# A change to a kernel

A Trainium2 kernel in Tile. Each change is traced through the code before it is run; then its result is given, and at the end why.

## The inputs

From the reference program:

~~~python
kernel_name = 'mk_prb_d2_jaxref_r4_e6f30c'
~~~

The reference program's inputs, by name, type and shape:

~~~text
L0_attn_x: float32 [8, 512, 256]
L0_attn_Wq: float32 [256, 1024]
L0_attn_bq: float32 [1024]
L0_attn_Wk: float32 [256, 1024]
L0_attn_bk: float32 [1024]
L0_attn_Wv: float32 [256, 1024]
L0_attn_bv: float32 [1024]
L0_attn_Wo: float32 [1024, 256]
L0_attn_bo: float32 [256]
L0_ffn_weight_int8: int8 [256, 256]
L0_ffn_weight_scale: float32 [256, 1]
L0_ffn_bias: float32 [256]
L1_attn_compare_left: float32 [256, 64]
L1_attn_compare_right: float32 [256, 64]
L1_attn_threshold: float32 [1]
L1_attn_gate_bias: float32 [1]
L1_ffn_W_r: float32 [256, 256]
L1_ffn_W_k: float32 [256, 256]
L1_ffn_W_v: float32 [256, 256]
L1_ffn_mu_r: float32 [256]
L1_ffn_mu_k: float32 [256]
~~~

## The kernel

This version passes the check below.

~~~python
from contextlib import ExitStack
import concourse.bass as bass
import concourse.tile as tile
from concourse import mybir
from concourse.masks import make_causal_mask, make_identity
from concourse._compat import with_exitstack
F32 = mybir.dt.float32
BF16 = mybir.dt.bfloat16
I8 = mybir.dt.int8
AF = mybir.ActivationFunctionType
ALU = mybir.AluOpType
AX = mybir.AxisListType
PSUM = bass.MemoryType.PSUM
P = 128
B, S, D = 8, 512, 256
H, L = 16, 64
NT = S // P
NK = D // P
NG = H // 4
NP = H // 2
KC = 64
WARM = 13
LN_EPS = 1e-5
Q_EPS = 1e-5
MASKED = -8e9
BIG = 3.0e38
Q = 32
NH = NP // 4
UNITS = ((15,), (14, 0), (13, 1), (12, 2), (11, 3), (10, 4), (9, 5), (8, 6), (7,))
RUNS = (UNITS[0:2], UNITS[2:4], UNITS[4:6], UNITS[6:8], UNITS[8:9])
PLACE = {i: n for n, i in enumerate(i for us in UNITS for i in us)}
BIAS = 2 * S
TURNS = BIAS + 3 * NP
ROUND = 12582912.0
@with_exitstack
def two_layers(
    ctx: ExitStack, tc, x, turns, Wq, Wk, Wv, Wo, w8, rows, sides, second, gates, out,
):
    nc = tc.nc
    const = ctx.enter_context(tc.tile_pool(name="const", bufs=1))
    big = ctx.enter_context(tc.tile_pool(name="big", bufs=2))
    small = ctx.enter_context(tc.tile_pool(name="small", bufs=8))
    xpool = ctx.enter_context(tc.tile_pool(name="xpool", bufs=1))
    far = ctx.enter_context(tc.tile_pool(name="far", bufs=1, space=bass.MemoryType.DRAM))
    ps = ctx.enter_context(tc.tile_pool(name="ps", bufs=8, space=PSUM))
    def bank(name):
        return ps.tile([P, S], F32, tag="b", name=name)
    def whole(name, columns=S):
        t = big.tile([P, NK * (S + 1)], F32, tag="big", name=name)
        return t[:, : NK * columns].rearrange("p (k n) -> p k n", k=NK)
    def tokens(b):
        return x[b].rearrange("(t p) c -> p t c", p=P)
    def output_tile(name):
        return xpool.tile([P, NT, D], F32, tag="x1", name=name, bufs=3)
    x1_far = [far.tile([P, NT * D], F32, name=f"x1f_{b}") for b in range(B - 1)]
    xn_far = [far.tile([P, NK * S], F32, name=f"xnf_{b}") for b in range(B)]
    def load_x(b, parts=1):
        t = xpool.tile([P, NT, D], F32, tag="x", name=f"x_{b}")
        for h in range(parts):
            rows = slice(h * NT // parts, (h + 1) * NT // parts)
            nc.sync.dma_start(t[:, rows, :], tokens(b)[:, rows, :])
        return t
    cs = const.tile([P, TURNS], F32, name="cs")
    wqkv = [const.tile([P, NG, NK, 4 * L], F32, name=f"w{n}") for n in "qkv"]
    def load_group(which, g, n=1):
        nc.sync.dma_start(wqkv[which][:, g : g + n], (Wq, Wk, Wv)[which][:, g : g + n])
    x_next = [load_x(0, 2)]
    load_group(0, 0)
    load_group(1, 0)
    nc.sync.dma_start(cs, turns)
    load_group(0, 1)
    load_group(1, 1)
    load_group(2, 0, 2)
    ident = const.tile([P, P], F32, name="ident")
    make_identity(nc, ident)
    warm = bank("warm")
    for _ in range(WARM):
        nc.tensor.matmul(warm[:, :P], ident, ident, start=True, stop=True)
    cmask = const.tile([P, S], F32, name="cmask")
    nc.gpsimd.memset(cmask, 0.0)
    for j in range(4):
        own = cmask[j * Q : j * Q + Q, S - Q :]
        nc.gpsimd.affine_select(
            out=own, in_=own, compare_op=ALU.is_ge, fill=MASKED, base=0,
            pattern=[[-1, Q]], channel_multiplier=1,
        )
    mhalf = const.tile([P, NT], F32, name="mhalf")
    nc.gpsimd.memset(mhalf, -0.5)
    crl = const.tile([P, NK, 2 * KC], F32, name="crl")
    w2 = wqkv[1].rearrange("p g k n -> p (g k n)")[:, : 3 * NK * D].rearrange(
        "p (j k n) -> p j k n", j=3, k=NK
    )
    gs = const.tile([P, 2 * NK + 2], F32, name="gs")
    nmus = const.tile([P, 2 * NK], F32, name="nmus")
    tg = gs[:, 2 * NK :]
    w8b = const.tile([P, NK, D], BF16, name="w8b")
    rw = const.tile([P, 3, D], F32, name="rw")
    bob = rw[:, 1, :]
    xs = const.tile([P, 2], F32, name="xs")
    def load_second():
        nc.scalar.dma_start(crl, sides.rearrange("(k p) n -> p k n", p=P))
        nc.scalar.dma_start(gs, gates)
    def spread_second():
        nc.vector.tensor_scalar(crl[:, :, :KC], crl[:, :, :KC], 1.0 / D**0.5, None, ALU.mult)
        nc.vector.tensor_scalar(nmus, gs[:, : 2 * NK], -1.0, 1.0, ALU.mult, ALU.add)
    def statistics(src, name, parts=1):
        st = small.tile([P, NT, 6], F32, tag="st", name=f"st_{name}", bufs=2)
        mv = small.tile([P, NT, 2], F32, tag="mv", name=f"mv_{name}", bufs=2)
        ve = small.tile([P, NT], F32, tag="ve", name=f"ve_{name}", bufs=2)
        rstd = small.tile([P, NT], F32, tag="rstd", name=f"rstd_{name}", bufs=2)
        for h in range(parts):
            rows = slice(h * NT // parts, (h + 1) * NT // parts)
            for t in range(NT)[rows]:
                nc.vector.bn_stats(st[:, t, :], src[:, t, :])
            for t in range(NT)[rows]:
                nc.vector.bn_aggr(mv[:, t, :], st[:, t, :])
            nc.vector.tensor_scalar(ve[:, rows], mv[:, rows, 1], LN_EPS, None, ALU.add)
            nc.gpsimd.tensor_tensor(rstd[:, rows], ve[:, rows], mhalf[:, rows], ALU.pow)
        return mv, rstd
    def normalise(src, dst, stats):
        mv, rstd = stats
        for t in range(NT):
            nc.vector.tensor_scalar(
                dst[:, t, :], src[:, t, :], mv[:, t, 0:1], rstd[:, t : t + 1],
                ALU.subtract, ALU.mult,
            )
    x1s = {}
    def fetch_output(b, dst):
        x1s[b] = dst
        nc.sync.dma_start(dst.rearrange("p t n -> p (t n)"), x1_far[b])
    def fetch_input(b, r):
        nc.sync.dma_start(r.rearrange("p a n -> p (a n)"), xn_far[b])
        return r
    def quantise(b, r, xq):
        r = r.rearrange("p a n -> p (a n)")
        xq_ = xq.rearrange("p k n -> p (k n)")
        nc.gpsimd.tensor_scalar(r, r, xs[:, 1:2], ROUND, ALU.mult, ALU.add)
        nc.gpsimd.tensor_scalar(xq_, r, -ROUND, -128.0, ALU.add, ALU.max)
        nc.gpsimd.tensor_scalar(xq_, xq_, 127.0, 127.0, ALU.min, ALU.min)
    def clip(r, xq):
        r = r.rearrange("p a n -> p (a n)")
        xq_ = xq.rearrange("p k n -> p (k n)")
        nc.vector.tensor_scalar(xq_, r, -ROUND, -128.0, ALU.add, ALU.max)
        nc.vector.tensor_scalar(xq_, xq_, 127.0, 127.0, ALU.min, ALU.min)
    def add_quantised(b, half, xq, u):
        rows = slice(2 * half, 2 * half + 2)
        acc = bank(f"acc_{b}_{half}").rearrange("p (j n) -> p j n", j=2)
        for j in range(2):
            tok = bass.ts(2 * half + j, P)
            for k in range(NK):
                nc.tensor.matmul(
                    acc[:, j, :], xq[:, k, tok], w8b[:, k, :], start=(k == 0), stop=(k == NK - 1)
                )
        u = u.rearrange("p (j n) -> p j n", j=2)
        for j in range(2):
            nc.vector.scalar_tensor_tensor(
                u[:, j, :], acc[:, j, :], xs[:, 0:1], rw[:, 0, :], ALU.mult, ALU.mult
            )
        nc.gpsimd.tensor_tensor(x1s[b][:, rows, :], x1s[b][:, rows, :], u, ALU.add)
    xns, xts, mixed, lr, pcs, sums = {}, {}, {}, {}, {}, {}
    def norm(b, dst):
        xns[b] = dst
        stats = statistics(x1s[b], f"b{b}")
        return lambda: normalise(x1s[b], dst, stats)
    def turn_input(b, dst):
        nc.vector.memset(dst[:, :, 0:1], 0.0)
        for k in range(NK):
            pb = bank(f"pyt_{b}_{k}")
            for t in range(NT):
                nc.tensor.transpose(
                    pb[:, bass.ts(t, P)], xns[b][:, t, bass.ts(k, P)], ident
                )
            nc.scalar.copy(dst[:, k, 1:], pb)
        xts[b] = dst
    def sides_of(b, one, two):
        pb = bank(f"plr_{b}")
        for k in range(NK):
            nc.tensor.matmul(
                pb, crl[:, k, :], xts[b][:, k, 1:], start=(k == 0), stop=(k == NK - 1)
            )
        nc.scalar.copy(one, pb)
        nc.sync.dma_start(two[:KC, :], one[KC:, :])
        nc.sync.dma_start(two[KC:, :], one[:KC, :])
        lr[b] = one, two
    first_sides = wqkv[0].rearrange("p g k n -> p (g k n)")[:, : 2 * S].rearrange(
        "p (t s) -> p t s", t=2
    )
    with ExitStack() as c0:
        c0.enter_context(tc.manual_schedule())
        def pool(name, bufs, **kw):
            return c0.enter_context(tc.tile_pool(name=name, bufs=bufs, **kw))
        work = pool("work", 1)
        qk = pool("qk", 4)
        prob = pool("prob", 4)
        attp = pool("att", 4)
        away = pool("away", 2, space=bass.MemoryType.DRAM)
        def line(name):
            return work.tile([P, S], F32, tag="w", name=name, bufs=2)
        wo = work.tile([P, NP, D], F32, name="wo")
        rest = {}
        def load_rest():
            rest[0] = work.tile([P, NK, D // 4], mybir.dt.int32, tag="xq", name="w8i")
            for dst, src in (
                (wo, Wo.rearrange("(c p) n -> p c n", p=P)),
                (rest[0], w8.rearrange("(k p) n -> p k n", p=P)),
                (rw, rows.to_broadcast([P, 3 * D]).rearrange("p (r n) -> p r n", r=3)),
            ):
                nc.scalar.dma_start(dst, src)
        def spread_rest():
            nc.vector.tensor_copy(w8b, rest.pop(0).bitcast(I8))
            nc.gpsimd.tensor_tensor(bob, bob, rw[:, 2, :], ALU.add)
        xnT = {}
        amax = work.tile([P, B], F32, name="amax")
        normed, seen = {}, {}
        def look_at(b):
            xt = x_next.pop(0)
            seen[b] = xt, statistics(xt, f"a{b}", parts=2 if b == 0 else 1)
        def prepare(b):
            xt, stats = seen.pop(b)
            normalise(xt, xt, stats)
            normed[b] = xt
            nc.vector.tensor_reduce(
                amax[:, b : b + 1], xt, AX.XY, ALU.max, apply_absolute_value=True
            )
        def transpose_x(b):
            xn = normed.pop(b)
            xnT[b] = whole(f"xnT_{b}")
            for k in range(NK):
                pb = bank(f"pxt_{b}_{k}")
                for t in range(NT):
                    nc.tensor.transpose(
                        pb[:, bass.ts(t, P)], xn[:, t, bass.ts(k, P)], ident
                    )
                nc.scalar.copy(xnT[b][:, k, :], pb)
            nc.sync.dma_start(xn_far[b], xnT[b].rearrange("p k n -> p (k n)"))
        spread = {}
        def greatest():
            m = small.tile([P, 1], F32, tag="m", name="m", bufs=1)
            nc.vector.tensor_reduce(m, amax, AX.X, ALU.max)
            spread[0] = line("mm")[:, :P]
            nc.vector.tensor_copy(spread[0], m.to_broadcast([P, P]))
        def scale_of_x():
            pb = bank("pmax")
            nc.tensor.transpose(pb[:, :P], spread.pop(0), ident)
            g = small.tile([P, 1], F32, tag="g", name="g", bufs=1)
            nc.vector.tensor_reduce(g, pb[:, :P], AX.X, ALU.max)
            nc.vector.tensor_scalar(xs[:, 0:1], g, 1.0 / 127.0, Q_EPS, ALU.mult, ALU.max)
            nc.vector.reciprocal(xs[:, 1:2], xs[:, 0:1])
        atts = {}
        def fetch(b):
            x1s[b] = output_tile(f"x1_{b}")
            nc.sync.dma_start(x1s[b], tokens(b))
        def add_biases(b):
            for t in range(NT):
                nc.gpsimd.tensor_tensor(x1s[b][:, t, :], x1s[b][:, t, :], bob, ALU.add)
        products = {}
        def output_product(at, half):
            pw = bank(f"pw_{at}_{half}").rearrange("p (j n) -> p j n", j=2)
            for j in range(2):
                tok = bass.ts(2 * half + j, P)
                for p in range(4):
                    nc.tensor.matmul(
                        pw[:, j, :], atts[at, p][:, tok], wo[:, 4 * (at % NH) + p, :],
                        start=(p == 0), stop=(p == 3),
                    )
            products[at, half] = pw
        def add_output(at, half):
            b, g = divmod(at, NH)
            rows = slice(2 * half, 2 * half + 2)
            nc.vector.tensor_tensor(
                x1s[b][:, rows, :], products.pop((at, half)), x1s[b][:, rows, :], ALU.add
            )
            if g == NH - 1 and half == 1 and b < B - 1:
                nc.sync.dma_start(x1_far[b], x1s[b].rearrange("p t n -> p (t n)"))
        def finish(at):
            for half in range(2):
                output_product(at, half)
                add_output(at, half)
        heads_of, vs = {}, {}
        evicted, stores = {}, {}
        def project_qk(at, which):
            b, g = divmod(at, NG)
            w = wqkv[which]
            l, y = (
                work.tile([P, 2, S], F32, tag=tag, name=f"{tag}_{at}_{which}", bufs=2) for tag in "ly"
            )
            for t in range(2):
                pb = bank(f"pq_{at}_{which}_{t}")
                for k in range(NK):
                    nc.tensor.matmul(
                        pb, w[:, g, k, bass.ts(t, P)], xnT[b][:, k, :],
                        start=(k == 0), stop=(k == NK - 1),
                    )
                bias = BIAS + which * NP + 2 * g + t
                nc.scalar.activation(l[:, t, :], pb, AF.Identity, bias=cs[:, bias : bias + 1])
            for n in range(4):
                nc.sync.dma_start(y[bass.ts(n ^ 1, Q)], l[bass.ts(n, Q)])
            evicted[at, which] = l, y
        def turn_qk(at, which):
            l, y = evicted.pop((at, which))
            h = qk.tile([P, 2, S], F32, tag=f"h{which}", name=f"h_{at}_{which}")
            for dst, src, table in ((h, l, cs[:, :S]), (y, y, cs[:, S : 2 * S])):
                nc.vector.tensor_tensor(
                    dst, src, table[:, None, :].to_broadcast([P, 2, S]), ALU.mult
                )
            nc.gpsimd.tensor_tensor(h, h, y, ALU.add)
            heads_of[at, which] = h
        def project_v(at):
            b, g = divmod(at, NH)
            stores[at] = away.tile([4, P, NT * P], F32, tag="v", name=f"va_{at}")
            for half in range(2):
                v = work.tile([P, 4, 2, P], F32, tag="v", name=f"v_{at}_{half}", bufs=2)
                for j in range(2):
                    pb = bank(f"pv_{at}_{half}_{j}")
                    for k in range(NK):
                        nc.tensor.matmul(
                            pb.rearrange("p (g n) -> p g n", g=2),
                            xnT[b][:, k, bass.ts(2 * half + j, P)],
                            wqkv[2][:, 2 * g : 2 * g + 2, k, :],
                            start=(k == 0), stop=(k == NK - 1),
                        )
                    nc.scalar.copy(v[:, :, j, :], pb.rearrange("p (r n) -> p r n", r=4))
                nc.sync.dma_start(
                    stores[at][:, :, half * 2 * P : half * 2 * P + 2 * P].rearrange("r p n -> p r n"),
                    v.rearrange("p r t n -> p r (t n)"),
                )
        def load_v(at):
            there = stores.pop(at)
            vs[at] = work.tile([P, 4, NT, P], F32, tag="vr", name=f"vr_{at}")
            for j in range(4):
                nc.sync.dma_start(
                    vs[at][j * Q : j * Q + Q].rearrange("p c t n -> p c (t n)"),
                    there[j].rearrange("(c k) n -> k c n", c=4),
                )
        scored, chances, turned, sums_of, weighed = {}, {}, {}, {}, {}
        def scores(at, run):
            for us in RUNS[run]:
                banks = [bank(f"sc_{at}_{us[0]}_{e}") for e in range(2)]
                col = 0
                for i in us:
                    n = Q * (i + 1)
                    scored[at, i] = [b[:, col : col + n] for b in banks]
                    for j in range(4):
                        q, k = (heads_of[2 * at + j // 2, which] for which in range(2))
                        for e in range(2):
                            rows = slice(e * L, e * L + L)
                            nc.tensor.matmul(
                                scored[at, i][e][j * Q : j * Q + Q, :],
                                q[rows, j % 2, bass.ts(i, Q)], k[rows, j % 2, :n],
                                start=True, stop=True,
                            )
                    col += n
        def soften(at, run):
            if at not in sums_of:
                sums_of[at] = [
                    small.tile([P, 2 * len(PLACE)], F32, tag=f"{n}16", name=f"{n}_{at}", bufs=2)
                    for n in ("nm", "sm", "rs")
                ]
            nm, sm, _ = sums_of[at]
            for us in RUNS[run]:
                if (at, run) == (last, 0):
                    p = qk.tile([P, 2, S], F32, tag="h0", name=f"p_{at}_{us[0]}")
                else:
                    p = prob.tile([P, 2, S], F32, tag="p", name=f"p_{at}_{us[0]}")
                col = 0
                for i in us:
                    n = Q * (i + 1)
                    chances[at, i] = p[:, :, col : col + n]
                    for e, sc in enumerate(scored.pop((at, i))):
                        c = 2 * PLACE[i] + e
                        nc.vector.tensor_tensor_reduce(
                            p[:, e, col : col + n], sc, cmask[:, S - n :], -1.0 / L**0.5, BIG,
                            ALU.add, ALU.min, nm[:, c : c + 1],
                        )
                        nc.scalar.activation(
                            p[:, e, col : col + n], p[:, e, col : col + n], AF.Exp,
                            bias=nm[:, c : c + 1], scale=-1.0, accum_out=sm[:, c : c + 1],
                        )
                    col += n
        def divide(at, run):
            _, sm, rs = sums_of[at]
            for us in RUNS[run]:
                first = 2 * PLACE[us[0]]
                which = slice(first, first + 2 * len(us))
                nc.vector.reciprocal(rs[:, which], sm[:, which])
                for i in us:
                    for e in range(2):
                        c = 2 * PLACE[i] + e
                        p = chances[at, i][:, e, :]
                        nc.gpsimd.tensor_scalar(p, p, rs[:, c : c + 1], 1.0, ALU.mult, ALU.mult)
        def pitch(c):
            return NT * 4 - 4 * c - 1
        def turn(at, run):
            if at not in turned:
                turned[at] = [
                    prob.tile([P, 2, 4 * pitch(c) + 1, Q], F32, tag=f"t{c}", name=f"t_{at}_{c}", bufs=1)
                    for c in range(NT)
                ]
            for i in (i for us in RUNS[run] for i in us):
                p = chances.pop((at, i))
                for c in range(i // 4 + 1):
                    n = min(4, i + 1 - 4 * c)
                    at_ = i - 4 * c
                    nc.vector.transpose(
                        turned[at][c][:, :, at_ : at_ + (n - 1) * pitch(c) + 1 : pitch(c), :],
                        p[:, :, c * P : c * P + n * Q].rearrange("p e (c n) -> p e c n", n=Q),
                    )
        def weigh(at):
            t = turned.pop(at)
            banks = [bank(f"av_{at}_{j}") for j in range(4)]
            for i in range(S // Q):
                c, m = divmod(i, 4)
                for j in range(4):
                    rows = slice(j * Q, j * Q + Q)
                    for e in range(2):
                        nc.tensor.matmul(
                            banks[j][e * L : e * L + L, i * Q :],
                            vs[at][rows, m, c, bass.ts(e, L)],
                            t[c][rows, e, m * pitch(c) + m : m * pitch(c) + NT * 4 - 4 * c, :],
                            start=(i == 0), stop=(i == S // Q - 1),
                        )
            weighed[at] = banks
        def keep_weighed(at):
            g = at % NH
            for j, av in enumerate(weighed.pop(at)):
                atts[at, j] = attp.tile([P, S], F32, tag="att", name=f"att_{at}_{j}")
                bv = BIAS + 2 * NP + 4 * g + j
                nc.scalar.activation(atts[at, j], av, AF.Identity, bias=cs[:, bv : bv + 1])
        cuts = {}
        def cut(pool_, shape, tag, n, length=NT * D):
            t = pool_.tile(shape, F32, tag=tag, name=f"cut_{tag}", bufs=1)
            axes = " ".join("abcd"[: len(shape) - 1])
            t = t.rearrange(f"p {axes} -> p ({axes})")
            cuts[tag] = [t[:, k * length : (k + 1) * length] for k in range(n)]
        def by_tokens(t):
            return t.rearrange("p (t n) -> p t n", t=NT)
        late = {}
        def fetch_late(b):
            if b < B - 1:
                tag, k = {2: ("vr", 0), 3: ("vr", 1), 4: ("t1", 0), 5: ("t1", 1), 6: ("t2", 0)}[b]
                fetch_output(b, by_tokens(cuts[tag][k]))
            if b > 2:
                late[b] = fetch_input(b, cuts["wo"][b % 2].rearrange("p (k n) -> p k n", k=NK))
        def round_late(b):
            r = late[b].rearrange("p a n -> p (a n)")
            nc.gpsimd.tensor_scalar(r, r, xs[:, 1:2], ROUND, ALU.mult, ALU.add)
        def clip_late(b):
            xq = work.tile([P, NK, S], BF16, tag="xq", name=f"xq_{b}")
            clip(late.pop(b), xq)
            return xq
        def complete(b, xq):
            for half in range(2):
                add_quantised(b, half, xq, line(f"u_{b}_{half}"))
        def mix_before(b, s):
            mx = work.tile([P, NK, S], F32, tag="yl"[s], name=f"mix_{b}_{s}", bufs=2)
            for k in range(NK):
                nc.scalar.activation(
                    mx[:, k, :], xts[b][:, k, :S], AF.Copy,
                    scale=nmus[:, s * NK + k : s * NK + k + 1],
                )
            mixed[b, s] = mx
        def mix_own(b, s):
            mx = mixed[b, s]
            for k in range(NK):
                nc.vector.scalar_tensor_tensor(
                    mx[:, k, :], xts[b][:, k, 1:], gs[:, s * NK + k : s * NK + k + 1], mx[:, k, :],
                    ALU.mult, ALU.add,
                )
        def compare(b):
            one, two = lr.pop(b)
            es = [qk.tile([P, 2, S], F32, tag="h0", name=f"e_{b}_{n}") for n in range(2)]
            nm = small.tile([P, NT], F32, tag="nm4", name=f"nm4_{b}", bufs=2)
            nb = small.tile([P, NT], F32, tag="nb4", name=f"nb4_{b}", bufs=2)
            sm = small.tile([P, NT], F32, tag="sm4", name=f"sm4_{b}", bufs=2)
            rs = small.tile([P, NT], F32, tag="rs4", name=f"rs4_{b}", bufs=2)
            cs_ = [bank(f"c_{b}_{i}") for i in range(NT)]
            for i in range(NT):
                left, right = (one, two) if i % 2 == 0 else (two, one)
                rows = slice(i % 2 * KC, i % 2 * KC + KC)
                nc.tensor.matmul(
                    cs_[i], left[rows, bass.ts(i, P)], right[rows, :], start=True, stop=True
                )
            for i, c in enumerate(cs_):
                nc.vector.tensor_reduce(nm[:, i : i + 1], c, AX.X, ALU.max, negate=True)
                if i % 2:
                    two_ = slice(i - 1, i + 1)
                    nc.vector.tensor_scalar(
                        nb[:, two_], nm[:, two_], tg[:, 1:2], tg[:, 1:2], ALU.subtract, ALU.add
                    )
            for i, c in enumerate(cs_):
                e = es[i // 2][:, i % 2, :]
                nc.scalar.activation(
                    e, c, AF.Exp, bias=nb[:, i : i + 1], accum_out=sm[:, i : i + 1]
                )
                nc.vector.scalar_tensor_tensor(
                    e, c, tg[:, 0:1], e, ALU.is_gt, ALU.mult
                )
            nc.vector.reciprocal(rs, sm)
            pcs[b], sums[b] = es, rs
        def key(b):
            xk = mixed.pop((b, 1))
            kk = prob.tile([P, NK, S], F32, tag="p", name=f"kk_{b}")
            for m in range(NK):
                pb = bank(f"pk_{b}_{m}")
                for k in range(NK):
                    nc.tensor.matmul(
                        pb, w2[:, 1, k, bass.ts(m, P)], xk[:, k, :],
                        start=(k == 0), stop=(k == NK - 1),
                    )
                nc.scalar.activation(kk[:, m, :], pb, AF.Relu)
                nc.gpsimd.tensor_tensor(kk[:, m, :], kk[:, m, :], kk[:, m, :], ALU.mult)
            return kk
        def gate(b):
            xr = mixed.pop((b, 0))
            r = prob.tile([P, NT, D], F32, tag="p", name=f"gate_{b}")
            for half in range(2):
                pb = bank(f"pg_{b}_{half}").rearrange("p (j n) -> p j n", j=2)
                for j in range(2):
                    for k in range(NK):
                        nc.tensor.matmul(
                            pb[:, j, :], xr[:, k, bass.ts(2 * half + j, P)], w2[:, 0, k, :],
                            start=(k == 0), stop=(k == NK - 1),
                        )
                nc.scalar.activation(r[:, 2 * half : 2 * half + 2, :], pb, AF.Sigmoid)
            return r
        def value(b, half, r, kk):
            rows = slice(2 * half, 2 * half + 2)
            pb = bank(f"pvv_{b}_{half}").rearrange("p (j n) -> p j n", j=2)
            for j in range(2):
                for k in range(NK):
                    nc.tensor.matmul(
                        pb[:, j, :], kk[:, k, bass.ts(2 * half + j, P)], w2[:, 2, k, :],
                        start=(k == 0), stop=(k == NK - 1),
                    )
            nc.vector.tensor_tensor(r[:, rows, :], pb, r[:, rows, :], ALU.mult)
            nc.gpsimd.tensor_tensor(r[:, rows, :], r[:, rows, :], x1s[b][:, rows, :], ALU.add)
        def turn_chances(b):
            es = pcs.pop(b)
            pt = [qk.tile([P, 2, NT, P], F32, tag="h1", name=f"ptc_{b}_{n}") for n in range(2)]
            for i in range(NT):
                tr = bank(f"trc_{b}_{i}").rearrange("p (m n) -> p m n", m=NT)
                for m in range(NT):
                    nc.tensor.transpose(tr[:, m, :], es[i // 2][:, i % 2, bass.ts(m, P)], ident)
                if i % 2 == 0:
                    nc.scalar.copy(pt[i // 2][:, i % 2], tr)
                else:
                    nc.vector.tensor_copy(pt[i // 2][:, i % 2], tr)
            return pt
        def end(b, ats, pt, r, y):
            rs, xn = sums[b], xns[b]
            for at in ats:
                po = bank(f"po_{b}_{at}").rearrange("p (j n) -> p j n", j=2)
                for j in range(2):
                    for m in range(NT):
                        nc.tensor.matmul(
                            po[:, j, :], pt[at // 2][:, j, m, :], xn[:, m, :],
                            start=(m == 0), stop=(m == NT - 1),
                        )
                for j in range(2):
                    i = at + j
                    nc.vector.scalar_tensor_tensor(
                        y[:, i, :], po[:, j, :], rs[:, i : i + 1], r[:, i, :],
                        ALU.mult, ALU.add,
                    )
                    if b == B - 1:
                        nc.sync.dma_start(out[b].rearrange("(t p) c -> p t c", p=P)[:, i, :], y[:, i, :])
                if b < B - 1:
                    nc.sync.dma_start(
                        out[b].rearrange("(t p) c -> p t c", p=P)[:, at : at + 2, :], y[:, at : at + 2, :]
                    )
        last = B * NH - 1
        def project(at, which):
            for half in range(2):
                project_qk(2 * at + half, which)
        look_at(0)
        prepare(0)
        transpose_x(0)
        project_qk(0, 0)
        project_qk(0, 1)
        turn_qk(0, 0)
        project_qk(1, 0)
        turn_qk(0, 1)
        x_next.append(load_x(1))
        project_qk(1, 1)
        for which in (1, 0, 2):
            load_group(which, 2, 2)
        turn_qk(1, 0)
        project_v(0)
        turn_qk(1, 1)
        look_at(1)
        prepare(1)
        project_qk(2, 1)
        project_qk(2, 0)
        scores(0, 0)
        soften(0, 0)
        turn_qk(2, 1)
        divide(0, 0)
        project_qk(3, 1)
        load_v(0)
        load_rest()
        load_second()
        turn_qk(2, 0)
        project_qk(3, 0)
        scores(0, 1)
        soften(0, 1)
        turn(0, 0)
        divide(0, 1)
        for at in range(last):
            b, g = divmod(at, NH)
            two = at + 2 <= last
            if at >= 1:
                if g == 0 and b < B - 1:
                    fetch(b)
                if at in (last - 3, last - 2):
                    s_ = at - last + 3
                    fetch_output(s_, output_tile(f"x1e_{s_}"))
                    xnl = fetch_input(s_, work.tile([P, NK, S], F32, tag="xnl", name=f"xnl_{s_}"))
                scores(at, 0)
                turn(at - 1, 4)
                soften(at, 0)
                if at == last - 3:
                    scale_of_x()
                weigh(at - 1)
                keep_weighed(at - 1)
                turn_qk(2 * at + 2, 1)
                load_v(at)
                divide(at, 0)
                turn_qk(2 * at + 3, 1)
                if at == last - 2:
                    first_norm = norm(0, xpool.tile([P, NT, D], F32, tag="x", name="yn_0"))
                scores(at, 1)
                soften(at, 1)
                turn(at, 0)
            if g == 1 and b + 2 < B:
                look_at(b + 2)
            if at >= 1:
                divide(at, 1)
                project(at + 1, 0)
            elif at == 0:
                project_v(1)
            if at in (last - 3, last - 2):
                xq = work.tile([P, NK, S], BF16, tag="xq", name=f"xq_{s_}")
                quantise(s_, xnl, xq)
            if at == 0:
                turn_qk(3, 1)
            scores(at, 2)
            soften(at, 2)
            if at >= 1:
                turn_qk(2 * at + 2, 0)
            turn(at, 1)
            divide(at, 2)
            if g == 1 and b + 2 < B:
                prepare(b + 2)
            if at == last - 1:
                turn_qk(2 * at + 3, 0)
            if at >= 1:
                project_v(at + 1)
            else:
                transpose_x(1)
                x_next.append(load_x(2))
            if at == last - 1:
                break
            scores(at, 3)
            soften(at, 3)
            turn_qk(2 * at + 3, 0)
            turn(at, 2)
            divide(at, 3)
            if g == 0 and 1 <= b < B - 1:
                transpose_x(b + 1)
                if b + 2 < B:
                    x_next.append(load_x(b + 2))
            if at in (last - 3, last - 2):
                for half in range(2):
                    add_quantised(s_, half, xq, line(f"u_{s_}_{half}"))
            if 1 <= at < last - 1:
                finish(at - 1)
            if at == last - 2:
                first_norm()
            scores(at, 4)
            soften(at, 4)
            turn(at, 3)
            if two:
                project(at + 2, 1)
            divide(at, 4)
            if at == 0:
                spread_rest()
                spread_second()
                fetch(0)
            if g == 0 and b < B - 1:
                add_biases(b)
            if at == last - 4:
                greatest()
        at = last
        scores(at - 1, 3)
        soften(at - 1, 3)
        nc.sync.dma_start(w2, second.rearrange("j (k p) n -> p j k n", p=P))
        turn(at - 1, 2)
        divide(at - 1, 3)
        scores(at - 1, 4)
        soften(at - 1, 4)
        output_product(at - 2, 0)
        scores(at, 0)
        soften(at, 0)
        add_output(at - 2, 0)
        divide(at - 1, 4)
        output_product(at - 2, 1)
        turn_input(0, whole("yt_0", S + 1))
        for s in (1, 0):
            mix_before(0, s)
        turn(at - 1, 3)
        turn(at - 1, 4)
        add_output(at - 2, 1)
        fetch(B - 1)
        late[2] = fetch_input(2, work.tile([P, NK, S], F32, tag="xnl", name="xnl_2"))
        divide(at, 0)
        scores(at, 1)
        soften(at, 1)
        weigh(at - 1)
        for s in (1, 0):
            mix_own(0, s)
        stats_1 = statistics(x1s[1], "b1")
        divide(at, 1)
        keep_weighed(at - 1)
        load_v(at)
        add_biases(B - 1)
        turn(at, 0)
        scores(at, 2)
        soften(at, 2)
        sides_of(0, first_sides[:, 0, :], first_sides[:, 1, :])
        turn(at, 1)
        divide(at, 2)
        scores(at, 3)
        soften(at, 3)
        for half in range(2):
            output_product(at - 1, half)
        turn(at, 2)
        divide(at, 3)
        for half in range(2):
            add_output(at - 1, half)
        scores(at, 4)
        soften(at, 4)
        turn(at, 3)
        divide(at, 4)
        kk = key(0)
        turn(at, 4)
        r = gate(0)
        round_late(2)
        weigh(at)
        xq = clip_late(2)
        keep_weighed(at)
        cut(work, [P, 4, NT, P], "vr", 2)
        fetch_late(2)
        cut(prob, [P, 2, 4 * pitch(0) + 1, Q], "t0", 3)
        xns[1] = by_tokens(cuts["t0"][1])
        normalise(x1s[1], xns[1], stats_1)
        for half in range(2):
            value(0, half, r, kk)
        compare(0)
        finish(at)
        for b in range(B):
            if b == 0:
                cut(prob, [P, 2, 4 * pitch(1) + 1, Q], "t1", 2)
                cut(prob, [P, 2, 4 * pitch(2) + 1, Q], "t2", 1)
                cut(work, [P, NP, D], "wo", 2)
            if b + 3 < B:
                fetch_late(b + 3)
            if b > 0:
                compare(b)
                kk = key(b)
            if b + 1 < B:
                turn_input(b + 1, whole(f"yt_{b + 1}", S + 1))
            if b > 0 and b + 2 < B:
                xq = clip_late(b + 2)
            if b == 0:
                pt = turn_chances(b)
            elif b + 1 < B:
                mix_before(b + 1, 1)
                mix_own(b + 1, 1)
            if b > 0:
                r = gate(b)
            if b + 1 < B:
                sides_of(
                    b + 1, *(attp.tile([P, S], F32, tag="att", name=f"lr_{b + 1}_{n}") for n in range(2))
                )
            if b == 0:
                mix_before(1, 1)
                mix_own(1, 1)
            if b + 1 < B:
                mix_before(b + 1, 0)
            if b > 0:
                for half in range(2):
                    value(b, half, r, kk)
            if b + 3 < B:
                round_late(b + 3)
            if b > 0:
                pt = turn_chances(b)
            if b + 2 < B:
                complete(b + 2, xq)
            if b + 1 < B:
                mix_own(b + 1, 0)
            y = work.tile([P, NT, D], F32, tag="v", name=f"y_{b}", bufs=2)
            end(b, (0,), pt, r, y)
            if b + 2 < B:
                normal = norm(b + 2, by_tokens(cuts["t0"][(b + 2) % 3]))
            end(b, (2,), pt, r, y)
            if b + 2 < B:
                normal()
def _layouts(i):
    import numpy as np
    def groups(a):
        return np.asarray(a).reshape(NK, P, NG, 4 * L).transpose(1, 2, 0, 3)
    def heads(a, n):
        return np.asarray(a).reshape(n, H, L // 2, 2).transpose(0, 1, 3, 2).reshape(n, H * L)
    def cols(a):
        return np.asarray(a).reshape(-1, P).T
    def side(names, axis):
        return np.concatenate([np.asarray(i[n]) for n in names], axis=axis)
    angle = np.arange(S, dtype=np.float32)[None, :] * (
        np.float32(1.0)
        / np.float32(10000.0) ** (np.float32(2.0) * np.arange(L // 2, dtype=np.float32) / np.float32(L))
    )[:, None]
    return {
        "x": i["L0_attn_x"],
        "turns": np.concatenate(
            [np.tile(np.cos(angle), (4, 1)),
             np.tile(np.concatenate([-np.sin(angle), np.sin(angle)]), (2, 1)),
             cols(heads(i["L0_attn_bq"], 1)), cols(heads(i["L0_attn_bk"], 1)), cols(i["L0_attn_bv"])],
            axis=1,
        ),
        "Wq": groups(heads(i["L0_attn_Wq"], D)), "Wk": groups(heads(i["L0_attn_Wk"], D)),
        "Wv": groups(i["L0_attn_Wv"]), "Wo": i["L0_attn_Wo"],
        "w8": np.ascontiguousarray(np.asarray(i["L0_ffn_weight_int8"]).T).view(np.int32),
        "rows": np.concatenate(
            [np.asarray(i[n]).reshape(1, D) for n in ("L0_ffn_weight_scale", "L0_ffn_bias", "L0_attn_bo")],
            axis=1,
        ),
        "sides": side(("L1_attn_compare_left", "L1_attn_compare_right"), 1),
        "second": np.stack([np.asarray(i[f"L1_ffn_W_{n}"]).T for n in "rkv"]),
        "gates": np.concatenate(
            [cols(i["L1_ffn_mu_r"]), cols(i["L1_ffn_mu_k"]),
             np.tile(side(("L1_attn_threshold", "L1_attn_gate_bias"), 0).reshape(1, 2), (P, 1))],
            axis=1,
        ),
    }
def kernel(**inputs):
    import numpy as np
    import concourse.bacc as bacc
    from concourse.bass_utils import run_bass_kernel_spmd
    nc = bacc.Bacc("TRN2", target_bir_lowering=False, num_devices=1)
    arrays, args = {}, []
    for name, a in _layouts(inputs).items():
        a = np.ascontiguousarray(a)
        arrays[f"in_{name}"] = a
        args.append(
            nc.dram_tensor(f"in_{name}", a.shape, mybir.dt.from_np(a.dtype), kind="ExternalInput").ap()
        )
    args.append(nc.dram_tensor("out_0", (B, S, D), F32, kind="ExternalOutput").ap())
    with tile.TileContext(nc) as tc:
        two_layers(tc, *args)
    r = run_bass_kernel_spmd(nc, [arrays], core_ids=[0])
    return r.results[0]["out_0"]
~~~

## The check

Each version is built for the chip and then run in the instruction-level simulator with its race detector on. The run must end, and the outputs must be finite and agree with the reference within bounds. A version can fail by a data race, a semaphore race, a deadlock, NaN or inf, wrong values, a read of memory that it has not written, or a refusal by the build. The simulator fills memory that was never written with NaN and refuses most reads of bytes that still belong to an earlier tile. Tile gives a tile its slot at its first write; tiles of one tag take their slots in the order in which the code first writes them, while other ready work may be reordered; a deadlock over slots is found when the kernel is built. The race detector takes semaphore waits and drains, with what follows from them, as order. Queue order serves between TensorE's matmuls and transposes, except in the row-tile case below; on another engine it does not order a compute instruction's write after an earlier compute instruction's read, whatever the distance. It also counts as data races, when nothing orders them, two engines on one PSUM bank and 32-partition quadrant, reads included; two matmuls from different row tiles of one tiling mode into one bank and quadrant; and two Pool instructions in which different Q7 cores both read or both write the same 16 partitions, the cores being counted from each operand's start partition. A wait on an engine's compute instruction covers its earlier compute instructions. Most reads of SBUF or PSUM bytes last written under another tensor's name are refused, padding included.

## Change 1, to the kernel above

~~~diff
--- before.py
+++ after.py
@@ -34,7 +34,7 @@
 ROUND = 12582912.0
 @with_exitstack
 def two_layers(
-    ctx: ExitStack, tc, x, turns, Wq, Wk, Wv, Wo, w8, rows, sides, second, gates, out,
+    ctx: ExitStack, tc, x, xt, turns, Wq, Wk, Wv, Wo, w8, rows, sides, second, gates, out,
 ):
     nc = tc.nc
     const = ctx.enter_context(tc.tile_pool(name="const", bufs=1))
@@ -54,6 +54,7 @@
         return xpool.tile([P, NT, D], F32, tag="x1", name=name, bufs=3)
     x1_far = [far.tile([P, NT * D], F32, name=f"x1f_{b}") for b in range(B - 1)]
     xn_far = [far.tile([P, NK * S], F32, name=f"xnf_{b}") for b in range(B)]
+    stats_far = [far.tile([1, 2 * S], F32, name=f"sf_{b}") for b in range(B)]
     def load_x(b, parts=1):
         t = xpool.tile([P, NT, D], F32, tag="x", name=f"x_{b}")
         for h in range(parts):
@@ -222,6 +223,8 @@
             nc.vector.tensor_reduce(
                 amax[:, b : b + 1], xt, AX.XY, ALU.max, apply_absolute_value=True
             )
+        def keep_input(b):
+            nc.sync.dma_start(xn_far[b], xnT[b].rearrange("p k n -> p (k n)"))
         def transpose_x(b):
             xn = normed.pop(b)
             xnT[b] = whole(f"xnT_{b}")
@@ -232,7 +235,30 @@
                         pb[:, bass.ts(t, P)], xn[:, t, bass.ts(k, P)], ident
                     )
                 nc.scalar.copy(xnT[b][:, k, :], pb)
-            nc.sync.dma_start(xn_far[b], xnT[b].rearrange("p k n -> p (k n)"))
+            keep_input(b)
+        def send_statistics(b):
+            for n, t in enumerate((seen[b][1][0][:, :, 0], seen[b][1][1])):
+                nc.sync.dma_start(
+                    stats_far[b][0, n * S : n * S + S].rearrange("(t p) -> p t", p=P), t
+                )
+        def load_turned(b):
+            xnT[b] = whole(f"xnT_{b}")
+            nc.sync.dma_start(xnT[b].rearrange("p k n -> p (k n)"), xt[b])
+        def spread_statistics(b):
+            seen[b] = xpool.tile([P, 2, S], F32, tag="x", name=f"stats_{b}")
+            nc.sync.dma_start(
+                seen[b].rearrange("p r n -> p (r n)"), stats_far[b].to_broadcast([P, 2 * S])
+            )
+        def prepare_turned(b):
+            t = seen.pop(b)
+            for n, op in enumerate((ALU.subtract, ALU.mult)):
+                nc.vector.tensor_tensor(
+                    xnT[b], xnT[b], t[:, n, None, :].to_broadcast([P, NK, S]), op
+                )
+            nc.vector.tensor_reduce(
+                amax[:, b : b + 1], xnT[b], AX.XY, ALU.max, apply_absolute_value=True
+            )
+            keep_input(b)
         spread = {}
         def greatest():
             m = small.tile([P, 1], F32, tag="m", name="m", bufs=1)
@@ -650,7 +676,7 @@
             turn(at, 1)
             divide(at, 2)
             if g == 1 and b + 2 < B:
-                prepare(b + 2)
+                send_statistics(b + 2)
             if at == last - 1:
                 turn_qk(2 * at + 3, 0)
             if at >= 1:
@@ -665,10 +691,11 @@
             turn_qk(2 * at + 3, 0)
             turn(at, 2)
             divide(at, 3)
-            if g == 0 and 1 <= b < B - 1:
-                transpose_x(b + 1)
-                if b + 2 < B:
-                    x_next.append(load_x(b + 2))
+            if g == 0 and b + 2 < B:
+                x_next.append(load_x(b + 2))
+            if g == 1 and b + 2 < B:
+                load_turned(b + 2)
+                spread_statistics(b + 2)
             if at in (last - 3, last - 2):
                 for half in range(2):
                     add_quantised(s_, half, xq, line(f"u_{s_}_{half}"))
@@ -682,6 +709,8 @@
             if two:
                 project(at + 2, 1)
             divide(at, 4)
+            if g == 1 and b + 2 < B:
+                prepare_turned(b + 2)
             if at == 0:
                 spread_rest()
                 spread_second()
@@ -821,6 +850,7 @@
     )[:, None]
     return {
         "x": i["L0_attn_x"],
+        "xt": np.asarray(i["L0_attn_x"]).reshape(B, S, NK, P).transpose(0, 3, 2, 1).reshape(B, P, NK * S),
         "turns": np.concatenate(
             [np.tile(np.cos(angle), (4, 1)),
              np.tile(np.concatenate([-np.sin(angle), np.sin(angle)]), (2, 1)),
~~~

### Trace

1. The hunks in order.
   - Signature: adds `xt` after `x`.
   - `stats_far`: eight DRAM tiles `[1, 1024]`.
   - `keep_input(b)`: the store to `xn_far[b]`, split out of `transpose_x`.
   - `send_statistics`: writes mean and rstd to `stats_far[b]`.
   - `load_turned`: a "big" tile filled from `xt[b]`.
   - `spread_statistics`: a `[P, 2, S]` tile under xpool tag "x" (`bufs=1`).
   - `prepare_turned`: two VectorE ops in place on `xnT[b]`, a reduce into `amax`, and the store.
   - Main loop, after `divide(at, 2)`: `prepare` becomes `send_statistics`.
   - Main loop, after `divide(at, 3)`: the block `g == 0 and 1 <= b < B - 1` is replaced. A load is now issued at `g == 0 and b + 2 < B`. The turned load and statistics spread are issued at `g == 1`.
   - After `divide(at, 4)`: `prepare_turned(b + 2)`.
   - `_layouts`: adds `xt`.

2. Argument order and layout. The dict gives x, xt, turns, matching the signature. `xt` is reshaped (B, S, NK, P), then transposed to (B, P, NK, S). Row p of k holds channel k*128+p over tokens, which is what `transpose_x` puts in `xnT[b][p, k, s]`. This closes.

3. Statistics through DRAM. `seen[b][1]` is `(mv, rstd)`. `mv[:, :, 0]` is `[128, 4]`, and the destination `(t p) -> p t` puts token t*128+p at that offset. Both halves, 0..511 and 512..1023, are written before the broadcast read. The read uses the same tile name, so Tile tracks the dependency and orders it. No byte of the 1024 is unwritten. Mean is subtracted first, then rstd multiplied, as in `normalise`.

4. Operands of `prepare_turned`. `t[:, n, None, :]` broadcasts to `[P, 2, 512]` in SBUF. All operands start at partition 0, so no quadrant mismatch arises. The reduce goes over XY of `[P, 2, 512]` to one column. `scale_of_x` takes the maximum over all partitions, so the turned layout gives the same maximum.

5. Timing of `greatest`. It runs at `at == last - 4 = 11`, where b = 5 and g = 1. `prepare_turned(7)` stands just before it in that trip, so columns 0..7 of `amax` are written. This closes.

6. "big" slots, `bufs=2`. At at=1 `xnT_2` needs the slot of `xnT_0`. Its last readers are the projections of pair 1: `project_v(1)` at at=0 and the `project_qk(2, ...)` and `project_qk(3, ...)` calls before the loop. At at=3 `xnT_3` needs `xnT_1`. Its last reader is `project_v(3)` at at=2, already written in the code. `xnT_7` at at=11 needs `xnT_5`, last read at at=10. These slots advance in order.

7. Size of the "x" tag. `[P, 2, 512]` fp32 is 4096 bytes per partition, equal to `[P, 4, 256]`. There is no growth.

8. Order of the "x" tag, trip at=0 (b = 0, g = 0). Before the loop come `x_0` and `x_1`, and `look_at(1)` and `prepare(1)` have run. At at=0 the unchanged `else` branch runs `transpose_x(1)` and `x_next.append(load_x(2))`. Is the new load guarded against this trip? The old block had `1 <= b`. The new line is `if g == 0 and b + 2 < B: x_next.append(load_x(b + 2))`, and with b = 0 it is true. The `break` is only at last - 1. So `load_x(2)` is called twice in trip 0, and `x_next` holds two tiles, call them x_2 and x_2'.

9. Slot consequence. Tag "x" has one slot. x_2 takes it after `transpose_x(1)`. The first write of x_2' is an SP DMA a few lines later, before any reader of x_2. The readers of x_2 are the `bn_stats` of `look_at(2)`, called at at=1 (`g == 1 and b + 2 < B`) after `scores(1, 1)`, `soften(1, 1)` and `turn(1, 0)`. So x_2' needs a release that comes only from code one trip later.

10. Can the work up to `look_at(2)` proceed past the blocked DMA? Behind it on the SP queue in written order stand the four y moves per `project_qk` of `project(2, 1)` at the end of trip 0, then `load_v(1)`'s DMAs. The VectorE `turn_qk(4, 1)` at at=1 reads the `y` of those moves, and it is written before `look_at(2)`'s `bn_stats` on the same engine. With code order kept under `tc.manual_schedule()`, the DMA waits for `bn_stats`, `bn_stats` stands behind `turn_qk(4, 1)`, and that waits for DMAs behind the first. That is a cycle.

11. Would reordering open it? `bn_stats` of x_2 depends only on x_2 and small tags, so a scheduler free to hoist it could free the slot. The next link then repeats: `stats_2`, written at at=1, needs x_2' released. The reader of x_2' is the pop in `look_at(3)` at at=3. Meanwhile `prepare_turned(2)` at at=1 waits for `stats_2`, and `project(4, 1)` at at=2 waits for `xnT[2]`. Each later odd trip up to at=9 needs the same leap of two trips.

12. If every leap were made, what values would follow? `look_at(3)` pops x_2', which holds batch 2. `send_statistics(3)` would send batch 2's mean and rstd, and `prepare_turned(3)` would apply them to `xt[3]`. `look_at(4)` would pop x_3, and so on through `look_at(7)` popping x_6. Six pops meet seven loads, leaving x_7 unread. Batches 3..7 would be normalised with a neighbour's statistics, finite but wrong. So no schedule gives a right result.

13. Removed lines. `prepare` and `transpose_x` for batches 2..7 go. Nothing else pops `normed`, and the PSUM banks "pxt" simply vanish. `xn_far[b]` is still written for all batches through `keep_input`, before `fetch_input`.

14. Weighing. The layout, statistics transfer and amax order all hold. The fault is the dropped `1 <= b` guard: a second `load_x(2)` in trip 0 on a one-slot tag whose holder is read only in trip 1. In written order this is a slot deadlock, found when the kernel is built. Only a scheduler that hoists across two trips would get through, and it would end in wrong values. The deadlock ranks first and wrong values second.

Verdict before the run: it deadlocks (chance of passing: 3 in 100).

### Result

The version deadlocked.

~~~text
DeadlockException: Deadlock detected!
Tile x_2_716 (needed by I-717, InstDMACopy from kernel.py::62) is waiting for a slot of tag 'x' of pool 'xpool' (bufs=1); all of that tag's slots are held by x_2_637.
Tile sc_1_11_0_1111 (needed by I-1113, InstMatmult from kernel.py::373) is waiting for a slot of tag 'b' of pool 'ps' (bufs=8); all of that tag's slots are held by pq_4_0_0_1085, pq_4_0_1_1089, pq_5_0_0_1099, pq_5_0_1_1103, sc_1_12_0_1010, sc_1_12_1_1011, sc_1_13_0_992, sc_1_13_1_993.
If the tiles on a line above must be live at the same time, raise bufs= for their tag or give some of them another tag.
  line 888, in kernel: with tile.TileContext(nc) as tc:
~~~

## Trying a fix

Step 8 found it, with steps 9 and 10. The first message line is its second `load_x(2)`: x_2_716 waits at bufs=1 for the slot of x_2_637. The eight held `ps` banks, `pq_4_0`, `pq_5_0`, `sc_1_12` and `sc_1_13`, are trip 1 stalled behind that load. The repair must restore `1 <= b`.

~~~diff
--- before.py
+++ after.py
@@ -692,5 +692,5 @@
             turn(at, 2)
             divide(at, 3)
-            if g == 0 and b + 2 < B:
+            if g == 0 and 1 <= b < B - 2:
                 x_next.append(load_x(b + 2))
             if g == 1 and b + 2 < B:
~~~

Trip 0 now loads only x_2, and trips 2, 4, 6, 8 and 10 load x_3 to x_7, so six loads meet six pops. Each load follows the `prepare_turned` that frees its slot. The "big" slots also free in written order. The remaining risk is whatever the deadlock hid: the transposing store into `stats_far`, its broadcast read, or the stats tile sharing tag "x". Their addresses and values hold on recount, so a pass is likely. Chance of passing: 88 in 100.

The patched version passed the check.

The pass confirms that the duplicate load was the fault and that nothing hidden behind it fails the check; the patched version was not run on a chip. The patch cures the fault and gives up no part of the change. By the code, dropping the `load_x(2)` of the `else` branch should serve too, so `1 <= b` is not the only repair; that version was not run. The forecast's "Each load follows the `prepare_turned`" is false for x_2: `transpose_x(1)` frees its slot.

## Why change 1 failed

A tile of a tag with `bufs=1` gets its slot only when the previous holder's last reader is done, so where code order is kept under `tc.manual_schedule()` that reader must not depend on work queued behind the new tile's first write. The rule comes from `bufs=1` and the check's account of slots; the cycle's inner links are read from code order. Before the change, `g == 0 and 1 <= b < B - 1` kept that block's load out of trip 0, where the `else` branch already issues `load_x(2)`.

On a chip. The build stops while the instructions are being ordered, so no program exists and nothing reaches a chip.

The trace in hindsight. Steps 8 to 10 decided it, and they hold.

Step 10 rested on code order being kept under `tc.manual_schedule()`, and step 11 left hoisting open. The result settles that the hoist was not found. The trace did not foresee the PSUM line of the message, a consequence of the same stall.

Step 12's shifted statistics were not run. Its counts hold: seven loads from batch 2 on, six pops. The patched version has six loads and six pops, so it lacks that second fault. Its pass also bears out the transfer, layout and `amax` order of steps 2 to 5.

To carry over. When a change moves a prefetch and rewrites its guard, evaluate the new guard in the first trip and count loads against pops. On a tag with `bufs=1`, a second tile first written before the first one's reader is a slot deadlock if code order is kept under `tc.manual_schedule()` and that reader waits on work queued behind the second load.
